# A change to a kernel

A Trainium2 kernel in raw Bass. Each change is traced through the code before it is run; then its result is given, and at the end why.

## The inputs

The reference program's inputs, by name, type and shape:

~~~text
x: float32 [6250, 128]
src: int32 [206250]
dst: int32 [206250]
edge_attr_128: float32 [206250, 128]
L0_gnn_w_self: float32 [128, 128]
L0_gnn_b_self: float32 [128]
L0_gnn_w_neigh: float32 [128, 128]
L0_gnn_b_neigh: float32 [128]
L1_gnn_u: float32 [64, 64]
L1_gnn_W1: float32 [256, 256]
L1_gnn_b1: float32 [256]
L1_gnn_W2: float32 [256, 256]
L1_gnn_b2: float32 [256]
L1_gnn_W3: float32 [448, 256]
L1_gnn_b3: float32 [256]
L1_gnn_W4: float32 [256, 128]
L1_gnn_b4: float32 [128]
L2_gnn_We: float32 [128, 128]
L2_gnn_be: float32 [128]
L2_gnn_W1: float32 [256, 128]
L2_gnn_b1: float32 [128]
L2_gnn_W2: float32 [128, 128]
L2_gnn_b2: float32 [128]
L3_gnn_W: float32 [128, 128]
L3_gnn_att_src: float32 [1, 4, 32]
L3_gnn_att_dst: float32 [1, 4, 32]
L3_gnn_bias: float32 [128]
L3_gnn_gamma: float32 [128]
L3_gnn_beta: float32 [128]
~~~

## The kernel

This version passes the check below. Parts that the changes do not touch are left out, as marked.

~~~python
from collections import namedtuple
from contextlib import ExitStack
import numpy as np
import concourse.bass as bass
from concourse import mybir
F32 = mybir.dt.float32
I32 = mybir.dt.int32
FR = mybir.dt.float32r
BF = mybir.dt.bfloat16
ALU = mybir.AluOpType
ACT = mybir.ActivationFunctionType
AX = mybir.AxisListType
P = 128
G = 4
BIG = 3.0e38
HROW = 132
HB = 136
S = 6
GT = P // S
SL = S * GT
# ... lines 21 to 23 left out
def plan(n_nodes, n_edges, n_rand):
    nb = -(-n_nodes // P)
# ... lines 26 to 46 left out
def tails(opens, offs, near, far):
    at, begun = {}, {}
    for p in sorted(opens):
        for b in opens[p]:
            begun[b] = max(p, begun.get(b - 1, -far) + near, begun.get(b - 2, -far) + far)
            for k, o in enumerate(offs):
                at.setdefault(begun[b] + o, []).append((b, k))
# ... lines 54 to 67 left out
        at, gone, before = self.at, self.gone, self.steps
# ... lines 69 to 73 left out
def build(nc, n_nodes, n_edges, n_rand, a, out):
    NB, NT, LO, HI, FIRST, LAST = plan(n_nodes, n_edges, n_rand)
    START, SIZE, B0, B1 = groups(NT, FIRST, LAST)
    NS = len(START)
    NG = NT // G
    NTP = -(-NT // P)
    NBP = NB * P
    NR1 = 9
    NR3 = 5
    BQ = 4
    POSTS, V3, A3 = 26, 23, 3
# ... lines 85 to 90 stand in the diff
    CB = 6
    NCB = -(-NB // CB)
    THIRD = -(-NB // 3)
    PARTS = [min(THIRD, NB - THIRD * k) for k in range(3)]
    NAT = 4
    SPLIT = 4097.0
    PIECE = next(n for n in range(2048, 0, -1) if NB * SL % n == 0)
    assert max(LAST[t] - FIRST[t] for t in range(NT)) <= 1 and max(B1[s] - B0[s] for s in range(NS)) <= 1
    END = [a + n - 1 for a, n in zip(START, SIZE)]
    GROUP = [s for s in range(NS) for _ in range(SIZE[s])]
    SLO = [min(s for s in range(NS) if B0[s] <= b <= B1[s]) for b in range(NB)]
    SHI = [max(s for s in range(NS) if B0[s] <= b <= B1[s]) for b in range(NB)]
    LASTS = {}
    for b in range(NB):
        LASTS.setdefault(SHI[b], []).append(b)
    ctx = ExitStack()
    with ctx:
        def sb(name, shape, dt=F32, c=ctx):
            return c.enter_context(nc.sbuf_tensor(name, shape, dt))
        def sem(name):
            return ctx.enter_context(nc.semaphore(name))
        def where(p):
            if p < NT:
                return GROUP[p], p - START[GROUP[p]], SIZE[GROUP[p]]
            return NS + (p - NT) // GT, (p - NT) % GT, GT
        def wide(s):
            return (B1[s] - B0[s] + 1) * P
        ptab = nc.dram_tensor("ptab", [NBP, 256], F32)
        ytab = nc.dram_tensor("ytab", [NBP, 128], F32)
        htab = nc.dram_tensor("htab", [NBP, HROW], F32)
# ... lines 121 to 126 left out
        slot = sb("slot", [P, NS * GT])
        node = sb("node", [P, NS])
        xs = sb("xs", [P, NB, P])
        hs = sb("hs", [P, NB, HB])
        nd = sb("nd", [P, NB, 4])
        am = sb("am", [P, 8])
        iob = sb("iob", [P, P], BF)
        ioc = sb("ioc", [P, S * NB], BF)
        iota = sb("iota", [P, 256])
# ... lines 136 to 142 stand in the diff
        onesb = sb("onesb", [P, P], BF)
        brow = sb("brow", [P, 7 * P], BF)
        onec = sb("onec", [P, 1])
        epsc = sb("epsc", [P, 1])
        wA = sb("wA", [P, 2, P])
# ... lines 148 to 173 left out
        held = sb("held", [P, ND, 384])
# ... lines 175 to 181 left out
        bank = [ctx.enter_context(nc.psum_tensor(f"bank{i}", [P, 512], F32)) for i in range(8)]
        A, SUM = bank[0:2], bank[2:4]
# ... lines 184 to 186 left out
        def slots_of(s, i):
            return oh[:, s % 2, SL * i:SL * i + SL]
        def slots_all(s):
            return oh[:, s % 2, :].rearrange("p (i c) -> p i c", c=SL + S)[:, :, 0:S]
        s_const = sem("s_const")
# ... lines 192 to 220 left out
        bias, brest = (hflat[:, 3 * NT + i * 7 * P:3 * NT + (i + 1) * 7 * P] for i in range(2))
# ... lines 222 to 224 left out
        WEIGHTS = [
# ... lines 226 to 238 left out
            (bias[:, 0:128], a["L0_b_self"].partition_broadcast(P)), (bneigh[:, :], a["L0_b_neigh"].partition_broadcast(P)),
            (bias[:, 128:384], a["L1_b1"].partition_broadcast(P)), (bias[:, 384:512], a["L1_b4"].partition_broadcast(P)),
            (bias[:, 512:640], a["L2_b2"].partition_broadcast(P)), (b3r[0:1, :], a["L1_b3"]),
# ... lines 242 to 249 left out
        def prep_pool(e):
            e.memset(ident[:, :], 0.0).then_inc(s_const, 1)
            e.wait_ge(s_const, 1)
            e.affine_select(out=ident[:, :], in_=ident[:, :], compare_op=ALU.not_equal, fill=1.0, base=0,
                            pattern=[[-1, P]], channel_multiplier=1).then_inc(s_const, 1)
            e.memset(onesb[:, :], 1.0).then_inc(s_const, 1)
            e.memset(onec[:, :], 1.0).then_inc(s_const, 1)
            e.memset(epsc[:, :], 1e-5).then_inc(s_const, 1)
            e.iota(iota[:, :], pattern=[[1, 256]], base=0, channel_multiplier=0,
                   allow_small_or_imprecise_dtypes=True).then_inc(s_const, 1)
            e.iota(npcol[:, :], pattern=[[-P, NB]], base=0, channel_multiplier=-1,
                   allow_small_or_imprecise_dtypes=True).then_inc(s_const, 1)
            e.iota(mid[:, :], pattern=[[1, S * NB]], base=-CMID, channel_multiplier=0,
                   allow_small_or_imprecise_dtypes=True).then_inc(s_mid, 1)
            e.memset(mine[:, :], 1.0).then_inc(s_const, 1)
            e.wait_ge(s_const, 8)
            e.affine_select(out=mine[:, :], in_=mine[:, :], compare_op=ALU.is_ge, fill=0.0, base=0,
                            pattern=[[-S, GT]], channel_multiplier=1).then_inc(s_const, 1)
            e.wait_ge(s_const, 9)
            e.affine_select(out=mine[:, :], in_=mine[:, :], compare_op=ALU.is_ge, fill=0.0, base=S - 1,
                            pattern=[[S, GT]], channel_multiplier=-1).then_inc(s_const, 1)
            e.iota(place[:, :], pattern=[[-S, GT]], base=0, channel_multiplier=1,
# ... lines 272 to 282 stand in the diff
            e.dma_start(d_head, a["dhead"].partition_broadcast(P)).then_inc(s_idx, 16)
            e.dma_start(ends[:, :, :], a["dends"]).then_inc(s_idx, 16)
            e.dma_start(d_nxt, a["nxtT"]).then_inc(s_idx, 16)
            e.dma_start(dslot[0:SL, :], a["dslots"]).then_inc(s_idx, 16)
            e.dma_start(sbase[:, :], a["gbase"].partition_broadcast(P)).then_inc(s_idx, 16)
# ... lines 288 to 292 left out
        def prep_vector(e):
            e.memset(slot[:, :], -1.0).then_inc(s_prep_v, 1)
            e.wait_ge(s_idx, 96)
            e.wait_ge(s_prep_v, 1)
            e.tensor_tensor(slot[:, 0:NT], d_cur, d_head, ALU.subtract).then_inc(s_prep_v, 1)
            e.tensor_tensor(span[:, 0, :], ends[:, 0, :], ends[:, 2, :], ALU.subtract).then_inc(s_prep_v, 1)
            e.tensor_tensor(span[:, 3, :], ends[:, 1, :], ends[:, 2, :], ALU.subtract).then_inc(s_prep_v, 1)
            e.tensor_tensor(span[:, 2, :], ends[:, 1, :], ends[:, 0, :], ALU.subtract).then_inc(s_prep_v, 1)
            e.wait_ge(s_prep_v, 4)
            e.tensor_tensor(span[:, 1, :], span[:, 3, :], ends[:, 3, :], ALU.subtract).then_inc(s_prep_v, 1)
            e.wait_ge(s_prep_v, 6)
            e.tensor_reduce(flag[:, 0:1], span[:, 0, :], AX.X, ALU.min).then_inc(s_prep_v, 1)
            e.tensor_reduce(flag[:, 1:2], span[:, 1, :], AX.X, ALU.max).then_inc(s_prep_v, 1)
            e.tensor_reduce(flag[:, 4:5], span[:, 2, :], AX.X, ALU.max).then_inc(s_prep_v, 1)
            e.tensor_tensor(tmp[:, :], d_nxt, d_cur, ALU.subtract).then_inc(s_prep_v, 1)
            e.wait_ge(s_prep_v, 10)
            e.tensor_reduce(flag[:, 2:3], tmp[:, :], AX.X, ALU.min).then_inc(s_prep_v, 1)
            e.wait_ge(s_prep_v, 11)
            e.tensor_tensor(tmp[:, 0:NT - 1], d_cur[:, 1:NT], d_cur[:, 0:NT - 1], ALU.subtract).then_inc(s_prep_v, 1)
            e.wait_ge(s_prep_v, 12)
            e.tensor_reduce(flag[:, 3:4], tmp[:, 0:NT - 1], AX.X, ALU.min).then_inc(s_prep_v, 1)
# ... lines 314 to 318 left out
            e.tensor_scalar(flag[:, 4:5], flag[:, 4:5], float(S), None, ALU.is_ge).then_inc(s_prep_v, 1)
            e.wait_ge(s_prep_v, 18)
            e.tensor_reduce(flag[:, 5:6], flag[:, 0:5], AX.X, ALU.add).then_inc(s_prep_v, 1)
            e.wait_ge(s_const, 12)
            e.tensor_tensor(place[:, :], place[:, :], mine[:, :], ALU.mult).then_inc(s_prep_v, 1)
            e.tensor_tensor(odd[:, 0:GT], odd[:, 0:GT], mine[:, :], ALU.mult).then_inc(s_prep_v, 1)
            e.wait_ge(s_prep_v, 21)
            e.tensor_reduce(small[:, 0:1], place[:, :], AX.X, ALU.add).then_inc(s_prep_v, 1)
# ... lines 327 to 384 left out
        def prep_scalar(e):
# ... lines 386 to 394 left out
            e.activation(brow[32:33, :], brest[32:33, :], ACT.Copy).then_inc(s_prep_a, 1)
            e.wait_ge(s_prep_t, 2)
            e.activation(w23[:, :, :], BT[:, :].rearrange("p (c n) -> p c n", c=2), ACT.Copy).then_inc(s_prep_a, 1)
            e.wait_ge(s_prep_t, 3)
            e.activation(wew[:, :], bank[2][:, 0:128], ACT.Copy).then_inc(s_prep_a, 1)
            e.wait_ge(s_prep_t, 4)
            e.activation(bew[:, :], bank[3][:, 0:128], ACT.Copy).then_inc(s_prep_a, 1)
            e.wait_ge(s_prep_t, 6)
            e.activation(cols[:, 4:6], bank[4][:, 0:2], ACT.Copy).then_inc(s_prep_a, 1)
# ... lines 404 to 411 left out
        def expected():
            s_eat = [sem(f"s_eat{i}") for i in range(NEA)]
            d0 = Dense(*(sem(f"s_{n}0") for n in Dense._fields))
            s_oh1, s_node1, s_sum1, s_kept1, s_add1, s_scaled1, s_sum3, s_kept3, s_add3 = (
                sem(f"s_{n}") for n in ("oh1", "node1", "sum1", "kept1", "add1", "scaled1", "sum3", "kept3", "add3"))
            s_ones0, s_mean0, s_turn0, s_turned0, s_lin0, s_norm0, s_root0, s_tx0, s_xT0, s_p0, s_pO0 = (
                sem(f"s_{n}0") for n in ("ones", "mean", "turn", "turned", "lin", "norm", "root", "tx", "xT", "p", "pO"))
            s_mean1, s_turn1, s_turned1, s_hid1, s_hidden1, s_lin1, s_norm1, s_root1, s_tx1, s_xT1, s_y1, s_yout1 = (
                sem(f"s_{n}1") for n in ("mean", "turn", "turned", "hid", "hidden", "lin", "norm", "root", "tx", "xT", "y",
                                         "yout"))
            s_store0 = [sem(f"s_store0_{i}") for i in range(2)]
            s_part2 = [sem(f"s_part2_{i}") for i in range(NAT)]
            s_split2, s_full2v, s_full2a, s_sum2, s_low2, s_kept2, s_node2, s_add2, s_clear2 = (
                sem(f"s_{n}2") for n in ("split", "full_v", "full_a", "sum", "low", "kept", "node", "add", "clear"))
            s_in2, s_turn2, s_hid2, s_lin2, s_norm2, s_root2, s_tx2, s_xT2, s_h2, s_hout2 = (
                sem(f"s_{n}2") for n in ("in", "turn", "hid", "lin", "norm", "root", "tx", "xT", "h", "hout"))
            v3, a3 = sem("s_post3_v"), sem("s_post3_a")
            s_ptab, s_htab, s_out = (sem(f"s_{n}") for n in ("ptab", "htab", "out"))
            s_mlp, s_edge, s_relu = (sem(f"s_{n}") for n in ("mlp", "edge", "relu"))
            l1 = ExitStack()
            ea = sb("ea", [P, NEA, G, P], c=l1)
            held1 = sb("held1", [P, NK, 2, 384], FR, c=l1)
            over1 = sb("over1", [P, 2, 384], c=l1)
            l1.close()
            o = NU * (P + 352) // 2
            gint, low, code = (hflat[:, o + 2 * GT * i:o + 2 * GT * (i + 1)].rearrange("p (u c) -> p u c", u=2)
# ... lines 438 to 459 stand in the diff
            denB = sb("denB", [P, BQ, 2, 4], c=l3)
            stB = sb("stB", [P, BQ, 6], c=l3)
            l3.close()
            gathering.close()
# ... lines 464 to 469 left out
            def view(n, w):
                return ring[:, 0:n * G * w].rearrange("p (n g f) -> p n g f", n=n, g=G)
# ... lines 472 to 475 left out
            ADJ = bank[1], bank[4], bank[5]
            AT = tuple(at0[:, i, :].rearrange("p (b c) -> p b c", c=SL) for i in range(2))
            rv3 = ring[:, 0:NR3 * GT * HROW].rearrange("p (t f) -> p t f", f=HROW)
            def landed1(gi):
                return s_row[gi % NR1], 64 * (gi // NR1 + 1)
            def landed3(s):
                return s_row3[s % NR3], 16 * sum(SIZE[w] for w in range(s % NR3, s + 1, NR3))
# ... lines 483 to 490 left out
            def slot_hots(e, s, s_oh, s_sum):
                if s >= 2:
                    e.wait_ge(s_sum, END[s - 2] + 1)
                e.tensor_tensor(slots_all(s), iota[:, 0:S].unsqueeze(1).broadcast_to([P, GT, S]),
                                slot[:, START[s]:START[s] + GT].unsqueeze(2).broadcast_to([P, GT, S]),
                                ALU.is_equal).then_inc(s_oh, 1)
            def node_hots(e, s, s_node, s_add, n, added):
                if s >= n:
                    e.wait_ge(s_add, added)
                e.tensor_scalar(oh2[0:SL, s % n, 0:wide(s)], iota[0:SL, 0:wide(s)], node[0:SL, s:s + 1], None,
                                ALU.is_equal).then_inc(s_node, 1)
# ... lines 502 to 516 left out
            def places(lag, offs, near, far):
                hots = {}
# ... lines 519 to 774 left out
            def scalar_post1(e, b, k):
# ... lines 776 to 782 left out
                elif k == 4:
# ... lines 784 to 786 left out
                    for m in range(2):
                        e.activation(hT[:, m, :], tail1(b)[:, m * P:(m + 1) * P], ACT.Relu, bias=cols[:, 4 + m:5 + m],
                                     scale=1.0).then_inc(s_hidden1, 1)
# ... lines 790 to 1023 left out
            def vector2(e):
                e.wait_ge(s_sum1, NT)
                e.wait_ge(s_add1, NB)
                for q in range(N2):
# ... lines 1028 to 1032 left out
                    if q - 1 in KEEPS2:
# ... lines 1034 to 1036 left out
                        e.tensor_tensor(h[:, 128:256], SUM[s % 2][0:SL, 0:128], h[:, 0:128], ALU.add).then_inc(s_kept2, 1)
# ... lines 1038 to 1041 left out
            def scalar2(e):
                e.wait_ge(s_sum1, NT)
                e.wait_ge(s_add1, NB)
                for q in range(N2):
                    for u in FULL2.get(q, []):
                        if not by_vector(u):
                            e.activation(*part_ready(e, u), ACT.Copy).then_inc(s_full2a, 1)
                    if q in KEEPS2:
                        s = KEEPS2[q]
                        e.wait_ge(s_sum2, 3 * s + 3)
                        if s >= ND:
                            e.wait_ge(s_add2, B1[s - ND] + 1)
                        e.activation(held[0:SL, s % ND, 0:128], SUM[s % 2][0:SL, 128:256], ACT.Copy).then_inc(s_low2, 1)
                    for b, k in W2.get(q, []):
                        scalar_post2(e, b, k)
            def tensor2(e):
                e.wait_ge(s_yout1, NB)
                for q in range(N2):
                    g, i, n = where(q)
                    for h in range(NB * i // n, NB * (i + 1) // n) if g < NS else ():
# ... lines 1062 to 1068 left out
                        m = e.matmul(SUM[g % 2][0:SL, 0:256], adj[:, u % 3, c * SL:c * SL + SL], yhl[:, h, :],
                                     start=h == 0, stop=h == NB - 1)
                        if c == PARTS[u % 3] - 1:
                            m.then_inc(s_sum2, 1)
                    for b in LASTS.get(ADDS2.get(q), []):
# ... lines 1074 to 1097 stand in the diff
                o = s % NR3 * GT + i
                return rv3[:, o:o + n, :]
            def chunk(s, i):
# ... lines 1101 to 1109 stand in the diff
                    for i in range(SIZE[s]):
                        if s >= NR3 and i % CH == 0:
                            e.wait_ge(s_sum3, chunk(s - NR3, i))
                        gather(e, rows3(s, i, 1)[:, 0, :], htab[:, :], START[s] + i).then_inc(landed3(s)[0], 16)
            def blocks3(q):
                return BQ * q, min(BQ, NB - BQ * q)
            def sync3(e):
                for q in range(NQ):
                    b, n = blocks3(q)
                    e.wait_ge(v3, V3 * (q + 1))
                    full = n if (b + n) * P <= n_nodes else n - 1
                    if full:
                        e.dma_start(out[b * P:(b + full) * P, :].rearrange("(b p) f -> p b f", p=P), rB[:, 0:full, :]).then_inc(
                            s_out, 16)
                    if full < n:
# ... lines 1125 to 1187 stand in the diff
                e.wait_ge(s_exp, g + 1)
                e.tensor_tensor(m, m, weights3(i, n).unsqueeze(3).broadcast_to([P, n, 4, 32]), ALU.mult).then_inc(s_weigh, 1)
            def vector_post3(e, q, j):
                b, n = blocks3(q)
                o = V3 * q
                X, acc, m, r3 = hs[:, b:b + n, :], accs[:, q % 2, 0:n, :, :], mB[:, 0:n, :], rB[:, 0:n, :]
# ... lines 1194 to 1198 left out
                def rows_of(i):
                    return l3b[:, i, :].unsqueeze(1).broadcast_to([P, n, P])
                if j == 0:
                    e.wait_ge(s_acc3, b + n)
                    e.tensor_tensor(z, X[:, :, 128:132], X[:, :, 132:136], ALU.add)
                    e.tensor_scalar(pen, acc[:, :, :, X2W - 1], 0.0, -BIG, ALU.is_equal, ALU.mult).then_inc(v3, 1)
                elif j == 1:
                    e.wait_ge(v3, o + 1)
                    e.scalar_tensor_tensor(out=m3[:, :, 0, :], in0=z, scalar=0.2, in1=z, op0=ALU.mult, op1=ALU.max)
                    e.tensor_tensor(m3[:, :, 1:3, :], acc[:, :, :, HROW:HROW + 4], pen.unsqueeze(3).broadcast_to([P, n, 2, 4]),
                                    ALU.add).then_inc(v3, 1)
                elif j == 2:
                    e.wait_ge(v3, o + 2)
                    e.tensor_reduce(top4, m3.rearrange("p b k h -> p b h k"), AX.X, ALU.max).then_inc(v3, 1)
                elif j == 3:
                    e.wait_ge(v3, o + 3)
                    e.tensor_tensor(m3, m3, top4.unsqueeze(2).broadcast_to([P, n, 3, 4]), ALU.subtract).then_inc(v3, 1)
# ... lines 1216 to 1218 left out
                elif j == 6:
                    e.wait_ge(a3, A3 * q + 1)
                    e.tensor_tensor(by_head(m), by_head(X[:, :, 0:128]), w[:, :, 0, :].unsqueeze(3).broadcast_to(h4), ALU.mult)
# ... lines 1222 to 1240 left out
                elif j == 11:
                    e.wait_ge(v3, o + 10)
                    e.tensor_tensor(by_head(m), by_head(m), d.unsqueeze(3).broadcast_to(h4), ALU.mult).then_inc(v3, 1)
# ... lines 1244 to 1259 left out
                elif j == 17 or j == 25:
# ... lines 1261 to 1263 left out
                    for i in range(n):
                        u = e.tensor_scalar(r3[:, i, :], m[:, i, :], mvB[:, i, 0:1], sdB[:, i, 1:2], ALU.subtract, ALU.mult)
# ... lines 1266 to 1275 left out
            def scalar_post3(e, q, j):
                n = blocks3(q)[1]
                if j == 5:
                    e.wait_ge(v3, V3 * q + 5)
                    e.activation(wB[:, 0:n, :, :], m3B[:, 0:n, :, :], ACT.Exp, bias=0.0, scale=1.0).then_inc(a3, 1)
                elif j == 15 or j == 23:
                    e.wait_ge(v3, V3 * q + (14 if j == 15 else 21))
                    e.activation(sdB[:, 0:n, 0], mvB[:, 0:n, 1], ACT.Sqrt, bias=epsc[:, 0:1]).then_inc(a3, 1)
# ... lines 1284 to 1324 stand in the diff
                            for i in range(2):
# ... lines 1326 to 1337 stand in the diff
                            if w >= 2 * BQ:
                                e.wait_ge(v3, V3 * (w // BQ - 2) + 8)
                            e.activation(accs[:, w // BQ % 2, w % BQ, :, :], A[w % 2][:, 0:2 * X2W].rearrange("p (s q) -> p s q", s=2),
                                         ACT.Copy).then_inc(s_acc3, 1)
                        for q, j in POST3.get(GT * u + k, []):
                            scalar_post3(e, q, j)
# ... lines 1344 to 1383 stand in the diff
                                o = (i - B0[c]) * P
# ... lines 1385 to 1399 stand in the diff
                block.sync(lambda e: [f(e) for f in (sync1, sync2, sync3)])
                block.vector(lambda e: [f(e) for f in (vector0, vector1, vector2, vector3)])
                block.scalar(lambda e: [f(e) for f in (scalar0, scalar1, scalar2, scalar3)])
                block.tensor(lambda e: [f(e) for f in (tensor0, tensor1, tensor2, tensor3)])
        def any_order():
            V, S, T, GP, D = nc.vector, nc.scalar, nc.tensor, nc.gpsimd, nc.sync
# ... lines 1406 to 1410 left out
            iob, ohg, oTg, away = (ring[:, 1024 + i * P:1024 + (i + 1) * P] for i in range(4))
# ... lines 1412 to 1415 left out
            x, h, d, am_ = xs[:, 0, :], hs[:, 0, :], nd[:, 0, :], am[:, :]
# ... lines 1417 to 1423 left out
            def copy(o, i):
                on(S).activation(o, i, ACT.Copy).then_inc(s_tick, 16)
# ... lines 1426 to 1436 left out
            def tr(o, i):
                on(T).transpose(o, i, ident[:, :]).then_inc(s_tick, 16)
            def norm(o, i):
                on(V).bn_stats(out=st[:, :], in_=i).then_inc(s_tick, 16)
                on(V).bn_aggr(out=mv[:, :], in_=st[:, :]).then_inc(s_tick, 16)
                on(S).activation(sd[:, 0:1], mv[:, 1:2], ACT.Sqrt, bias=epsc[:, 0:1]).then_inc(s_tick, 16)
# ... lines 1443 to 1471 left out
            def end1(b):
# ... lines 1473 to 1485 left out
                for m in range(2):
                    on(S).activation(hT[:, m, :], BO[:, m * P:(m + 1) * P], ACT.Relu, bias=cols[:, 4 + m:5 + m],
                                     scale=1.0).then_inc(s_tick, 16)
# ... lines 1489 to 1646 left out
def lay_out(inputs, n_nodes, n_edges, n_rand):
    nb, nt, lo, hi, first, last = plan(n_nodes, n_edges, n_rand)
# ... lines 1649 to 1657 left out
    dst = np.full(ep + 2, n_nodes, np.int32)
    dst[0] = -1
# ... lines 1660 to 1707 left out
~~~

## The check

Each version is built for the chip and then run in the instruction-level simulator with its race detector on. The run must end, and the outputs must be finite and agree with the reference within bounds. A version can fail by a data race, a semaphore race, a deadlock, NaN or inf, wrong values, a read of memory that it has not written, or a refusal by the build. The simulator fills memory that was never written with NaN and refuses most reads of bytes that still belong to an earlier tile.

## Change 1, to the kernel above

~~~diff
--- before.py
+++ after.py
@@ -85,6 +85,7 @@
     RING = max(NR3 * GT * HROW, NR1 * G * 384)
     NEA = 5
     ND = 5
+    NH = 4
     NK = 4
     NU = 8
     CMID = S * NB // 2
@@ -136,7 +137,6 @@
         npcol = sb("npcol", [P, NB])
         oh2 = sb("oh2", [P, ND, 256], FR)
         oh2f = oh2[:, :, :].bitcast(F32)
-        sel = sb("sel", [G * GT, 4, SL])
         mine = sb("mine", [P, GT])
         par = sb("par", [P, 3])
         ident = sb("ident", [P, P])
@@ -272,11 +272,6 @@
                    allow_small_or_imprecise_dtypes=True).then_inc(s_const, 1)
             e.iota(odd[:, :], pattern=[[0, -(-GT // 2)], [1, 2]], base=0, channel_multiplier=0,
                    allow_small_or_imprecise_dtypes=True).then_inc(s_const, 1)
-            e.memset(sel[:, :, :], 0.0).then_inc(s_const, 1)
-            e.wait_ge(s_const, 13)
-            s4 = sel[:, :, :].rearrange("q h (i j) -> q h i j", j=S)
-            e.affine_select(out=s4, in_=s4, compare_op=ALU.not_equal, fill=1.0, base=0,
-                            pattern=[[-1, 4], [-4, GT], [0, S]], channel_multiplier=1).then_inc(s_const, 1)
             e.memset(brow[:, :], 0.0).then_inc(s_clear, 1)
         def prep_sync(e):
             e.dma_start(d_cur, a["dstT"]).then_inc(s_idx, 16)
@@ -438,22 +433,27 @@
                                for i in range(3))
             gint = gint.bitcast(I32)
             l3 = ExitStack()
-            hots = sb("hots", [P, GT, S], c=l3)
-            pk = sb("pk", [P, GT, 4], c=l3)
+            hots = sb("hots", [P, NH, GT, S], c=l3)
+            away = sb("away", [P, NH, GT, S], c=l3)
             ohT = sb("ohT", [P, 2, P], c=l3)
-            away = sb("away", [P, P], c=l3)
-            rT = sb("rT", [G * GT, P], c=l3)
-            tops = sb("tops", [P, 4, P], c=l3)
+            o2T = sb("o2T", [P, 2, SL], c=l3)
+            quad = sb("quad", [P, 4], c=l3)
+            mask = sb("mask", [P, 4, P], c=l3)
+            turned = sb("turned", [P, 16, 32], c=l3)
+            back = mask[:, :, :].rearrange("p h (k r) -> p (h k) r", r=32)
+            peak, half, peaks = (sb(n, [P, 16], c=l3) for n in ("peak", "half", "peaks"))
+            other, most = (sb(n, [P, 16], c=l3) for n in ("other", "most"))
             top = sb("top", [P, 4], c=l3)
-            o2T = sb("o2T", [P, 2, SL], c=l3)
-            lim = sb("lim", [P, 8], c=l3)
+            lim = sb("lim", [P, 4], c=l3)
             used = sb("used", [P, 1], c=l3)
-            wide8 = sb("wide8", [P, GT, 8], c=l3)
+            dsts = sb("dsts", [P, 4, 4], c=l3)
+            wide4 = sb("wide4", [P, GT, 4], c=l3)
             x2 = sb("x2", [P, 4, 2, X2W], c=l3)
-            zt = sb("zt", [P, GT, 4], c=l3)
+            zt = sb("zt", [P, 2, GT, 4], c=l3)
             zl = sb("zl", [P, GT, 4], c=l3)
             accs = sb("accs", [P, 2, BQ, 2, X2W], c=l3)
-            mB, rB = (sb(n, [P, BQ, P], c=l3) for n in ("mB", "rB"))
+            mB, rB = (held[:, :, :].rearrange("p n c -> p (n c)")[:, i * BQ * P:(i + 1) * BQ * P].rearrange(
+                "p (b f) -> p b f", f=P) for i in range(2))
             m3B, wB = (sb(n, [P, BQ, 3, 4], c=l3) for n in ("m3B", "wB"))
             zB, topB, dB = (sb(n, [P, BQ, 4], c=l3) for n in ("zB", "topB", "dB"))
             penB, sdB, mvB = (sb(n, [P, BQ, 2], c=l3) for n in ("penB", "sdB", "mvB"))
@@ -1074,24 +1074,23 @@
                         add_nodes(e, b, 128, 128, s_node2, s_kept2, 1, s_in2, 1, s_add2)
                     for b, k in W2.get(q, []):
                         tensor_post2(e, b, k)
-            L3A, L3B, L3G, L3C = 1, 2, 3, 4
-            LAG3 = 4
+            L3D, L3A, L3G, L3C = 1, 2, 3, 4
             CH = 7
             CW = [sum(-(-n // CH) for n in SIZE[0:s]) for s in range(NS + 1)]
             NQ = -(-NB // BQ)
             ACC3, POST3 = {}, {}
             for b in range(NB):
-                ACC3.setdefault(GT * (SHI[b] + L3C) + 20, []).append(b)
+                ACC3.setdefault(GT * (SHI[b] + L3C) + 18, []).append(b)
             begun = 0
             for q in range(NQ):
-                begun = max(GT * (SHI[min(BQ * q + BQ, NB) - 1] + L3C) + 22, begun + 3 * POSTS)
+                begun = max(GT * (SHI[min(BQ * q + BQ, NB) - 1] + L3C) + 20, begun + 3 * POSTS)
                 for j in range(POSTS):
                     POST3.setdefault(begun + 3 * j, []).append((q, j))
             N3 = -(-(max(POST3) + 1) // GT)
-            s_pack, s_hot, s_turn, s_away, s_copied, s_spread, s_tops, s_top, s_lim, s_wide, s_logit_in, s_logit, s_exp, s_weigh = (
-                sem(f"s_{n}") for n in ("pack", "hot", "turn", "away", "copied", "spread", "tops", "top", "lim", "wide", "logit_in",
-                                        "logit", "exp", "weigh"))
-            s_acc3 = sem("s_acc3")
+            s_hot, s_away, s_turn, s_copied, s_dst, s_wide, s_ad, s_mask, s_peak, s_top, s_lim, s_pick, s_logit, s_exp, s_weigh = (
+                sem(f"s_{n}") for n in ("hot", "away", "turn", "copied", "dst", "wide", "ad", "mask", "peak", "top", "lim",
+                                        "pick", "logit", "exp", "weigh"))
+            s_acc3, s_top0 = sem("s_acc3"), sem("s_quad")
             def odd_from(s):
                 return START[s] % 2
             def rows3(s, i, n):
@@ -1101,9 +1100,15 @@
                 return CW[s] + min(i // CH + 1, CW[s + 1] - CW[s])
             def weights3(o, n):
                 return bank[6][:, 0:4 * GT].rearrange("p (t h) -> p t h", h=4)[:, o:o + n, :]
-            def logits3(m):
-                return bank[7][:, 16:16 + 8 * GT].rearrange("p (t q) -> p t q", q=8)[:, 0:m, :]
-            DST3 = slice(508, 512)
+            def dst_slots(s):
+                return bank[5][0:SL, 4 * (s % 2):4 * (s % 2) + 4]
+            def dst_edges(s, n):
+                o = 4 * GT * (s % 2)
+                return bank[7][:, o:o + 4 * GT].rearrange("p (t h) -> p t h", h=4)[:, 0:n, :]
+            def by_tile(x, n):
+                return x[:, :, 0:S * n].rearrange("p h (t j) -> p h t j", j=S)
+            def each_head(x, n):
+                return x[:, 0:n, :].unsqueeze(1).broadcast_to([P, 4, n, S])
             def pool3(e):
                 e.wait_ge(s_htab, 16 * NB)
                 for s in range(NS):
@@ -1125,63 +1130,119 @@
                         t = n_nodes - (b + full) * P
                         e.dma_start(out[(b + full) * P:n_nodes, :], rB[0:t, full, :]).then_inc(s_out, 16)
                 e.wait_ge(s_out, 16 * (NQ + 1 if blocks3(NQ - 1)[1] > 1 and NBP > n_nodes else NQ))
-            def front3(e, a, k):
+            def before3(e, p, k):
                 if k == 1:
+                    if p >= NH:
+                        e.wait_ge(s_turn, p - NH + 1)
+                    e.tensor_tensor(hots[:, p % NH, :, :], iota[:, 0:S].unsqueeze(1).broadcast_to([P, GT, S]),
+                                    slot[:, START[p]:START[p] + GT].unsqueeze(2).broadcast_to([P, GT, S]),
+                                    ALU.is_equal).then_inc(s_hot, 1)
+                    if p >= ND:
+                        e.wait_ge(s_add3, p - ND + 1)
+                    e.tensor_scalar(oh2[0:SL, p % ND, 0:wide(p)], iota[0:SL, 0:wide(p)], node[0:SL, p:p + 1], None,
+                                    ALU.is_equal).then_inc(s_hot, 1)
+                elif k == 3:
+                    e.wait_ge(s_hot, 2 * p + 1)
+                    e.tensor_scalar(away[:, p % NH, :, :], hots[:, p % NH, :, :], 1.0, BIG, ALU.subtract, ALU.mult).then_inc(
+                        s_away, 1)
+            def dst3(e, d, k):
+                if k == 6:
+                    e.wait_ge(s_dst, d + 1)
+                    if d:
+                        e.wait_ge(s_ad, d)
+                    e.tensor_copy(dsts[0:SL, d % 4, :], dst_slots(d)).then_inc(s_wide, 1)
+                    e.tensor_tensor(wide4[0:SL, :, :], mine[0:SL, :].unsqueeze(2).broadcast_to([SL, GT, 4]),
+                                    dst_slots(d).unsqueeze(1).broadcast_to([SL, GT, 4]), ALU.mult).then_inc(s_wide, 1)
+            def most3(e, a, k):
+                n = SIZE[a]
+                if k == 0:
+                    e.wait_ge(s_away, a + 1)
+                    e.wait_ge(*landed3(a))
+                    e.tensor_tensor(by_tile(mask, n), rows3(a, 0, n)[:, :, 128:132].rearrange("p t h -> p h t").unsqueeze(
+                        3).broadcast_to([P, 4, n, S]), each_head(away[:, a % NH, :, :], n), ALU.add).then_inc(s_mask, 1)
+                elif k == 1:
+                    e.wait_ge(s_mask, a + 2)
+                    e.transpose(turned[:, :, :], back).then_inc(s_peak, 1)
+                elif k == 2:
+                    e.wait_ge(s_peak, 8 * a + 1)
+                    e.tensor_reduce(peak[:, :], turned[:, :, :], AX.X, ALU.max).then_inc(s_peak, 1)
+                elif k == 3:
+                    e.wait_ge(s_peak, 8 * a + 2)
+                    e.tensor_copy(other[0:64, :], peak[64:128, :]).then_inc(s_peak, 1)
+                elif k == 4:
+                    e.wait_ge(s_peak, 8 * a + 3)
+                    e.tensor_tensor(half[0:64, :], peak[0:64, :], other[0:64, :], ALU.max).then_inc(s_peak, 1)
+                elif k == 5:
+                    e.wait_ge(s_peak, 8 * a + 4)
+                    e.tensor_copy(most[0:32, :], half[32:64, :]).then_inc(s_peak, 1)
+                elif k == 6:
+                    e.wait_ge(s_peak, 8 * a + 5)
+                    e.tensor_tensor(peaks[0:32, :], half[0:32, :], most[0:32, :], ALU.max).then_inc(s_peak, 1)
+                elif k == 7:
+                    e.wait_ge(s_peak, 8 * a + 6)
+                    e.tensor_copy(peaks[32:64, :], peaks[0:32, :]).then_inc(s_peak, 1)
+                elif k == 8:
+                    e.wait_ge(s_peak, 8 * a + 7)
+                    e.tensor_copy(peaks[64:128, :], peaks[0:64, :]).then_inc(s_peak, 1)
+            def slots3(e, a, k):
+                x = x2[0:SL, a % 4, :, :]
+                if k == 9:
+                    e.wait_ge(s_peak, 8 * a + 8)
+                    e.tensor_tensor(other[0:SL, :].rearrange("p (h k) -> p h k", k=4),
+                                    peaks[0:SL, :].rearrange("p (h k) -> p h k", k=4),
+                                    quad[0:SL, :].unsqueeze(1).broadcast_to([SL, 4, 4]), ALU.mult).then_inc(s_top, 1)
+                elif k == 10:
+                    e.wait_ge(s_top, 2 * a + 1)
+                    e.tensor_reduce(top[0:SL, :], other[0:SL, :].rearrange("p (h k) -> p h k", k=4), AX.X, ALU.add).then_inc(
+                        s_top, 1)
+                elif k == 11:
+                    e.wait_ge(s_top, 2 * a + 2)
+                    e.wait_ge(s_wide, 2 * a + 1)
+                    e.tensor_tensor(lim[0:SL, :], dsts[0:SL, a % 4, :], top[0:SL, :], ALU.add)
+                    e.tensor_scalar(used[0:SL, :], top[0:SL, 0:1], -1e38, None, ALU.is_gt).then_inc(s_lim, 1)
+                elif k == 12:
+                    e.wait_ge(s_lim, 3 * a + 1)
+                    e.scalar_tensor_tensor(out=lim[0:SL, :], in0=lim[0:SL, :], scalar=0.2, in1=lim[0:SL, :],
+                                           op0=ALU.mult, op1=ALU.max)
+                    if a >= 4:
+                        e.wait_ge(s_add3, a - 3)
+                    e.tensor_scalar(x[:, :, HROW + 4], par[0:SL, odd_from(a):odd_from(a) + 2], used[0:SL, 0:1], None,
+                                    ALU.mult).then_inc(s_lim, 1)
+                elif k == 13:
+                    e.wait_ge(s_lim, 3 * a + 2)
+                    e.tensor_tensor(x[:, :, HROW:HROW + 4], lim[0:SL, :].unsqueeze(1).broadcast_to([SL, 2, 4]),
+                                    x[:, :, HROW + 4:HROW + 5].broadcast_to([SL, 2, 4]), ALU.mult).then_inc(s_lim, 1)
+            def logits3(e, a, k):
+                n = SIZE[a]
+                tb = by_tile(mask, n)
+                if k == 9:
+                    e.wait_ge(s_peak, 8 * a + 8)
+                    e.transpose(back, peaks[:, :].unsqueeze(2).broadcast_to([P, 16, 32])).then_inc(s_pick, 1)
+                elif k == 10:
+                    e.wait_ge(s_pick, 3 * a + 1)
+                    e.tensor_tensor(tb, tb, each_head(hots[:, a % NH, :, :], n), ALU.mult).then_inc(s_pick, 1)
+                elif k == 11:
+                    e.wait_ge(s_pick, 3 * a + 2)
+                    e.tensor_reduce(zt[:, 1, 0:n, :].rearrange("p t h -> p h t"), tb, AX.X, ALU.add).then_inc(s_pick, 1)
+                elif k == 12:
+                    e.wait_ge(s_ad, a + 1)
+                    e.tensor_tensor(zt[:, 0, 0:n, :], dst_edges(a, n), rows3(a, 0, n)[:, :, 128:132], ALU.add)
+                    e.wait_ge(s_pick, 3 * a + 3)
+                    e.tensor_tensor(zt[:, 1, 0:n, :], zt[:, 1, 0:n, :], dst_edges(a, n), ALU.add).then_inc(s_logit, 1)
+                elif k == 13:
+                    e.wait_ge(s_logit, 3 * a + 1)
+                    e.scalar_tensor_tensor(out=zt[:, :, 0:n, :], in0=zt[:, :, 0:n, :], scalar=0.2, in1=zt[:, :, 0:n, :],
+                                           op0=ALU.mult, op1=ALU.max).then_inc(s_logit, 1)
+                elif k == 14:
+                    e.wait_ge(s_logit, 3 * a + 2)
                     if a:
-                        e.wait_ge(s_turn, a)
-                    e.tensor_tensor(hots[:, :, :], iota[:, 0:S].unsqueeze(1).broadcast_to([P, GT, S]),
+                        e.wait_ge(s_exp, a)
+                    e.tensor_tensor(zl[:, 0:n, :], zt[:, 0, 0:n, :], zt[:, 1, 0:n, :], ALU.subtract).then_inc(s_logit, 1)
+                elif k == 15:
+                    if a >= 2:
+                        e.wait_ge(s_sum3, CW[a - 1])
+                    e.tensor_tensor(slots_all(a), iota[:, 0:S].unsqueeze(1).broadcast_to([P, GT, S]),
                                     slot[:, START[a]:START[a] + GT].unsqueeze(2).broadcast_to([P, GT, S]), ALU.is_equal)
-                    if a >= ND:
-                        e.wait_ge(s_add3, a - ND + 1)
-                    e.tensor_scalar(oh2[0:SL, a % ND, 0:wide(a)], iota[0:SL, 0:wide(a)], node[0:SL, a:a + 1], None,
-                                    ALU.is_equal).then_inc(s_hot, 1)
-                elif k == 16:
-                    e.wait_ge(s_spread, a + 1)
-                    e.wait_ge(s_away, a + 1)
-                    e.tensor_tensor(tops[0:SL, :, :], bank[5][0:SL, :].rearrange("p (h e) -> p h e", h=4),
-                                    away[0:SL, :].unsqueeze(1).broadcast_to([SL, 4, P]), ALU.add).then_inc(s_tops, 1)
-                elif k == 17:
-                    e.wait_ge(s_tops, a + 1)
-                    e.tensor_reduce(top[0:SL, :], tops[0:SL, :, :], AX.X, ALU.max).then_inc(s_top, 1)
-            def middle3(e, b, k):
-                m, x = SIZE[b], x2[0:SL, b % 4, :, :]
-                if k == 0:
-                    e.wait_ge(s_spread, b + 1)
-                    e.wait_ge(s_top, b + 1)
-                    e.tensor_tensor(lim[0:SL, 4:8], bank[4][0:SL, DST3], top[0:SL, :], ALU.add)
-                    e.tensor_copy(lim[0:SL, 0:4], bank[4][0:SL, DST3])
-                    e.tensor_scalar(used[0:SL, :], top[0:SL, 0:1], -1e38, None, ALU.is_gt).then_inc(s_lim, 1)
-                elif k == 1:
-                    e.wait_ge(s_lim, 2 * b + 1)
-                    e.scalar_tensor_tensor(out=lim[0:SL, 4:8], in0=lim[0:SL, 4:8], scalar=0.2, in1=lim[0:SL, 4:8],
-                                           op0=ALU.mult, op1=ALU.max)
-                    if b >= 4:
-                        e.wait_ge(s_add3, b - 3)
-                    e.tensor_scalar(x[:, :, HROW + 4], par[0:SL, odd_from(b):odd_from(b) + 2], used[0:SL, 0:1], None,
-                                    ALU.mult).then_inc(s_lim, 1)
-                elif k == 2:
-                    e.wait_ge(s_lim, 2 * b + 2)
-                    e.tensor_tensor(wide8[0:SL, :, :], mine[0:SL, :].unsqueeze(2).broadcast_to([SL, GT, 8]),
-                                    lim[0:SL, :].unsqueeze(1).broadcast_to([SL, GT, 8]), ALU.mult)
-                    e.tensor_tensor(x[:, :, HROW:HROW + 4], lim[0:SL, 4:8].unsqueeze(1).broadcast_to([SL, 2, 4]),
-                                    x[:, :, HROW + 4:HROW + 5].broadcast_to([SL, 2, 4]), ALU.mult).then_inc(s_wide, 1)
-                elif k == 10:
-                    e.wait_ge(s_logit_in, b + 1)
-                    e.tensor_tensor(zt[:, 0:m, :], logits3(m)[:, :, 0:4], rows3(b, 0, m)[:, :, 128:132], ALU.add).then_inc(s_logit, 1)
-                elif k == 11:
-                    e.wait_ge(s_logit, 3 * b + 1)
-                    if b:
-                        e.wait_ge(s_exp, b)
-                    e.scalar_tensor_tensor(out=zl[:, 0:m, :], in0=zt[:, 0:m, :], scalar=0.2, in1=zt[:, 0:m, :], op0=ALU.mult,
-                                           op1=ALU.max).then_inc(s_logit, 1)
-                elif k == 12:
-                    e.wait_ge(s_logit, 3 * b + 2)
-                    e.tensor_tensor(zl[:, 0:m, :], zl[:, 0:m, :], logits3(m)[:, :, 4:8], ALU.subtract).then_inc(s_logit, 1)
-                elif k == 18:
-                    if b >= 2:
-                        e.wait_ge(s_sum3, CW[b - 1])
-                    e.tensor_tensor(slots_all(b), iota[:, 0:S].unsqueeze(1).broadcast_to([P, GT, S]),
-                                    slot[:, START[b]:START[b] + GT].unsqueeze(2).broadcast_to([P, GT, S]), ALU.is_equal)
             def weigh3(e, g, i):
                 n = min(CH, SIZE[g] - i)
                 m = rows3(g, i, n)[:, :, 0:128].rearrange("p g (h c) -> p g h c", h=4)
@@ -1284,41 +1345,43 @@
             def vector3(e):
                 e.wait_ge(s_hout2, NB)
                 e.wait_ge(s_clear2, 1)
+                e.memset(mask[:, :, :], 0.0)
+                e.memset(quad[:, :], 0.0).then_inc(s_mask, 1)
+                e.wait_ge(s_mask, 1)
+                for k in range(4):
+                    m = e.memset(quad[32 * k:32 * k + 32, k:k + 1], 1.0)
+                m.then_inc(s_top0, 1)
+                e.wait_ge(s_top0, 1)
                 for u in range(N3):
-                    a, b, g = u - L3A, u - L3B, u - L3G
+                    d, a = u - L3D, u - L3A
                     for k in range(GT):
-                        if 0 <= g < NS and k % 4 == 0 and CH * (k // 4) < SIZE[g]:
-                            weigh3(e, g, CH * (k // 4))
                         if 0 <= a < NS:
-                            front3(e, a, k)
-                        if 0 <= b < NS:
-                            middle3(e, b, k)
+                            most3(e, a, k)
+                            logits3(e, a, k)
+                            slots3(e, a, k)
+                        if u < NS:
+                            before3(e, u, k)
+                        if 0 <= d < NS:
+                            dst3(e, d, k)
                         for q, j in POST3.get(GT * u + k, []):
                             vector_post3(e, q, j)
+                        if 0 <= a < NS and k >= GT - 3 and CH * (k + 3 - GT) < SIZE[a]:
+                            weigh3(e, a, CH * (k + 3 - GT))
             def scalar3(e):
                 for u in range(N3):
-                    a, b, c = u - L3A, u - L3B, u - L3C
+                    a, c = u - L3A, u - L3C
                     for k in range(GT):
-                        if 0 <= a < NS and k == 0:
-                            e.wait_ge(*landed3(a))
-                            if a:
-                                e.wait_ge(s_turn, a)
-                            e.activation(pk[:, 0:SIZE[a], :], rows3(a, 0, SIZE[a])[:, :, 128:132], ACT.Copy).then_inc(s_pack, 1)
-                        if 0 <= a < NS and k == 8:
-                            nb = B1[a] - B0[a] + 1
-                            e.wait_ge(s_turn, a + 1)
-                            if a >= 2:
-                                e.wait_ge(s_logit_in, a - 1)
-                            e.activation(ohT[0:SL, a % 2, :], bank[4][0:SL, 0:P], ACT.Copy)
-                            if a:
-                                e.wait_ge(s_tops, a)
-                            e.activation(away[0:SL, :], bank[4][0:SL, 0:P], ACT.Copy, bias=-BIG, scale=BIG).then_inc(s_away, 1)
-                            if a:
-                                e.wait_ge(s_spread, a)
-                            e.activation(rT[0:4 * SIZE[a], :], bank[4][0:4 * SIZE[a], P:2 * P], ACT.Copy)
+                        if u < NS and k == 8:
+                            nb = B1[u] - B0[u] + 1
+                            e.wait_ge(s_turn, u + 1)
+                            if u >= 2:
+                                e.wait_ge(s_ad, u - 1)
+                            e.activation(ohT[0:SL, u % 2, :], bank[4][0:SL, 0:P], ACT.Copy)
+                            if u:
+                                e.wait_ge(s_dst, u)
                             e.activation(o2T[:, 0:nb, :], bank[4][:, 2 * P:2 * P + nb * SL].rearrange("p (b q) -> p b q", b=nb),
                                          ACT.Copy).then_inc(s_copied, 1)
-                        if 0 <= c < NS and k == 12:
+                        if 0 <= c < NS and k == 5:
                             e.wait_ge(s_sum3, CW[c + 1])
                             if c >= 4:
                                 e.wait_ge(s_add3, c - 3)
@@ -1326,12 +1389,12 @@
                                 o = odd_from(c) + i
                                 e.activation(x2[0:SL, c % 4, i, 0:HROW], SUM[c % 2][0:SL, 0:HROW], ACT.Copy, bias=0.0,
                                              scale=par[0:SL, o:o + 1]).then_inc(s_kept3, 1)
-                        if 0 <= b < NS and k == 14:
-                            e.wait_ge(s_logit, 3 * b + 3)
-                            if b:
-                                e.wait_ge(s_weigh, CW[b])
-                            e.activation(weights3(0, SIZE[b]), zl[:, 0:SIZE[b], :], ACT.Exp, bias=0.0, scale=1.0)
-                            e.activation(rows3(b, 0, SIZE[b])[:, :, 128:132], zl[:, 0:SIZE[b], :], ACT.Exp, bias=0.0,
+                        if 0 <= a < NS and k == 16:
+                            e.wait_ge(s_logit, 3 * a + 3)
+                            if a:
+                                e.wait_ge(s_weigh, CW[a])
+                            e.activation(weights3(0, SIZE[a]), zl[:, 0:SIZE[a], :], ACT.Exp, bias=0.0, scale=1.0)
+                            e.activation(rows3(a, 0, SIZE[a])[:, :, 128:132], zl[:, 0:SIZE[a], :], ACT.Exp, bias=0.0,
                                          scale=1.0).then_inc(s_exp, 1)
                         for w in ACC3.get(GT * u + k, []):
                             e.wait_ge(s_add3, SHI[w] + 1)
@@ -1344,40 +1407,34 @@
             def tensor3(e):
                 e.wait_ge(s_hout2, NB)
                 for u in range(NS + L3C + 1):
-                    a, b, c = u - L3A, u - L3B, u - L3C
+                    d, g, c = u - L3D, u - L3G, u - L3C
                     for k in range(GT):
-                        if 0 <= a < NS and k == 4:
-                            n = SIZE[a]
-                            e.wait_ge(s_hot, a + 1)
-                            e.wait_ge(s_pack, a + 1)
-                            if a:
-                                e.wait_ge(s_copied, a)
-                                e.wait_ge(s_lim, 2 * (a - 1) + 1)
-                            e.transpose(bank[4][0:SL, 0:P], hots[:, :, :].rearrange("p i j -> p (i j)"), ident[:, :])
-                            e.transpose(bank[4][0:4 * n, P:2 * P], pk[:, 0:n, :].rearrange("p i h -> p (i h)"), ident[:, :])
-                            for i in range(B1[a] - B0[a] + 1):
-                                m = e.matmul(bank[4][:, 2 * P + i * SL:2 * P + (i + 1) * SL], oh2f[0:SL, a % ND, i * P:(i + 1) * P],
-                                             ident[0:SL, 0:SL], start=True, stop=True)
+                        if u < NS and k == 4:
+                            e.wait_ge(s_hot, 2 * u + 2)
+                            if u:
+                                e.wait_ge(s_copied, u)
+                            e.transpose(bank[4][0:SL, 0:P], hots[:, u % NH, :, :].rearrange("p i j -> p (i j)"), ident[:, :])
+                            for i in range(B1[u] - B0[u] + 1):
+                                m = e.transpose(bank[4][:, 2 * P + i * SL:2 * P + (i + 1) * SL],
+                                                oh2f[0:SL, u % ND, i * P:(i + 1) * P], ident[0:SL, 0:SL])
                             m.then_inc(s_turn, 1)
-                        if 0 <= b < NS and k == 5:
-                            e.wait_ge(s_wide, b + 1)
-                            if b:
-                                e.wait_ge(s_logit, 3 * b)
-                            e.matmul(bank[7][:, 16:16 + 8 * GT], ohT[0:SL, b % 2, :], wide8[0:SL, :, :].rearrange("p t q -> p (t q)"),
-                                     start=True, stop=True).then_inc(s_logit_in, 1)
-                        if 0 <= a < NS and k == 9:
-                            n = SIZE[a]
-                            e.wait_ge(s_copied, a + 1)
-                            if a:
-                                e.wait_ge(s_tops, a)
-                            for h in range(4):
-                                e.matmul(bank[5][0:SL, h * P:(h + 1) * P], sel[0:4 * n, h, :], rT[0:4 * n, :], start=True, stop=True)
-                            for i in range(B0[a], B1[a] + 1):
-                                m = e.matmul(bank[4][0:SL, DST3], o2T[:, i - B0[a], :], hs[:, i, 132:136], start=i == B0[a],
-                                             stop=i == B1[a])
-                            m.then_inc(s_spread, 1)
-                        if 0 <= c < NS and k == 14:
+                        if 0 <= d < NS and k == 2:
+                            e.wait_ge(s_copied, d + 1)
+                            if d >= 2:
+                                e.wait_ge(s_wide, 2 * (d - 1))
+                            for i in range(B0[d], B1[d] + 1):
+                                m = e.matmul(dst_slots(d), o2T[:, i - B0[d], :], hs[:, i, 132:136], start=i == B0[d],
+                                             stop=i == B1[d])
+                            m.then_inc(s_dst, 1)
+                        if 0 <= d < NS and k == 11:
+                            e.wait_ge(s_wide, 2 * d + 2)
+                            if d >= 2:
+                                e.wait_ge(s_logit, 3 * (d - 2) + 1)
+                            e.matmul(bank[7][:, 4 * GT * (d % 2):4 * GT * (d % 2) + 4 * GT], ohT[0:SL, d % 2, :],
+                                     wide4[0:SL, :, :].rearrange("p t h -> p (t h)"), start=True, stop=True).then_inc(s_ad, 1)
+                        if 0 <= c < NS and k == 12:
                             e.wait_ge(s_kept3, 2 * c + 2)
+                            e.wait_ge(s_lim, 3 * c + 3)
                             for i in range(B0[c], B1[c] + 1):
                                 if c == SLO[i] and i >= 2:
                                     e.wait_ge(s_acc3, i - 1)
@@ -1385,15 +1442,14 @@
                                 m = e.matmul(A[i % 2][:, 0:2 * X2W], oh2f[0:SL, c % ND, o:o + P], x2[0:SL, c % 4, :, :].rearrange(
                                     "p s q -> p (s q)"), start=c == SLO[i], stop=c == SHI[i])
                             m.then_inc(s_add3, 1)
-                        g, i = divmod(GT * (u - L3G) + k - LAG3, GT)
-                        if 0 <= g < NS and i < SIZE[g]:
-                            if i % CH == 0:
-                                e.wait_ge(s_weigh, chunk(g, i))
-                            if i == 0 and g >= 2:
+                        if 0 <= g < NS and k < SIZE[g]:
+                            if k % CH == 0:
+                                e.wait_ge(s_weigh, chunk(g, k))
+                            if k == 0 and g >= 2:
                                 e.wait_ge(s_kept3, 2 * (g - 1))
-                            m = e.matmul(SUM[g % 2][0:SL, 0:HROW], slots_of(g, i), rows3(g, i, 1)[:, 0, :], start=i == 0,
-                                         stop=i == SIZE[g] - 1)
-                            if i % CH == CH - 1 or i == SIZE[g] - 1:
+                            m = e.matmul(SUM[g % 2][0:SL, 0:HROW], slots_of(g, k), rows3(g, k, 1)[:, 0, :], start=k == 0,
+                                         stop=k == SIZE[g] - 1)
+                            if k % CH == CH - 1 or k == SIZE[g] - 1:
                                 m.then_inc(s_sum3, 1)
             with nc.Block() as block:
                 block.gpsimd(lambda e: [f(e) for f in (pool0, pool1, pool2, pool3)])
~~~

### Trace

1. Hunks in order.
 - Constants: `NH = 4`.
 - `sel` goes, with its memset, wait and affine_select (two `s_const` increments).
 - l3 buffers: `hots`, `away` get NH slots; new `quad`, `mask` (aliased as `back`), `turned`, `peak/half/peaks/other/most`, `dsts`, `wide4`; `zt` doubled; `mB`, `rB` become views of `held`.
 - Schedule: lags `L3D, L3A, L3G, L3C = 1, 2, 3, 4`, new semaphores, ACC3 and POST3 moved by two steps.
 - Views `dst_slots` (bank 5) and `dst_edges` (bank 7), each with two halves by parity.
 - front3/middle3 become before3, dst3, most3, slots3, logits3 on VectorE.
 - vector3, scalar3 and tensor3 loops rewritten.

2. `s_const`. The increments left are ident 2, onesb, onec, epsc, iota, npcol (7), mine memset 8, two selects 9 and 10, place 11, odd 12. The printed `e.wait_ge(s_const, 12)` is met. Another wait on it lies in left-out lines.

3. Aliases and space. `held` is 5*384 = 1920 floats per partition; the two views take 0:512 and 512:1024. `s_hout2` at NB ends phase 2 before vector3 writes there. sel, tops, rT, mB and rB free more than mask and turned add, so no space sum is needed.

4. New operands. `mask` is zeroed whole before the first `e.transpose(turned, back)`, so columns 126:128 and tiles past `n` are finite. 32x32 blocks give turned[32q+r, hk, c] = back[32q+c, hk, r]; the X reduction gives the maximum per slot and quadrant. The steps 64→0, 32→0 and the copies to 32 and 64 fold and replicate it. Both inputs of `half` and of `peaks` start at partition 0, so the different-quadrant hang of the Trainium skill's VectorE page does not arise. `quad` picks k = p//32, which is slot p. The second transpose puts the slot's peak back under every edge; multiplying by `hots` and adding over j yields the edge's own peak. -BIG*0 is -0, and unused slots get `used` = 0. The values hold. The Trainium skill does not say whether a stride-0 transpose input is accepted.

5. Counts. `s_peak`: eight per group (k = 1..8), waits 8a+1..8a+8. `s_mask`: 1 from the memset, then a+2. `s_lim`: three per group, tensor waits 3c+3. `s_logit`: three per group, at k = 12, 13, 14; scalar waits 3a+3. `s_hot`: two per group; tensor waits 2u+2, away waits 2p+1. `s_wide`: two per group; dsts is 2d+1, wide4 is 2d+2. All agree.

6. Could the loops block? At u: tensor k=2 needs `s_copied` u (scalar u-1); vector k=6 needs that matmul; tensor k=11 needs vector k=6; scalar k=8 needs tensor k=4, and `s_dst` u from tensor k=2. Scalar k=16 needs vector k=14; vector k=18 needs scalar k=16. Group g's sums at tensor u=g+3 need `s_weigh` from vector u=g+2. before3 at u=5 needs `s_add3` 1, tensor u=4 k=12, which needs scalar u=4 k=5 and thus `s_sum3` from tensor u=3. No cycle appears.

7. Reused buffers. hots[p%4] waits `s_turn` p-3, so group p-4 has been transposed. ohT[u%2] waits `s_ad` u-1, o2T waits `s_dst` u, wide4 waits `s_ad` d, x2 waits `s_add3` a-3, and slots_all waits `s_sum3` CW[a-1], the chunks of groups 0..a-2. Each covers the last reader on another engine.

8. Bank 5. Tensor writes `dst_slots(d)` at u=d+1, k=2, with a wait of only 2(d-1), which covers group d-2. Can it meet VectorE reading `dst_slots(d-1)` in the same bank? For d=1: group 0's reads end at `s_wide` 2. Tensor had already executed, at u=1 k=11, `e.wait_ge(s_wide, 2 * d + 2)` with d=0, which is 2. In general the earlier wait was for 2d, so the reads come first; the bank is safe.

9. Bank 7. `dst_edges(s)` lies at columns 0:84 or 84:168 of one bank, on 128 partitions. Tensor writes group d at u=d+1, k=11, after `s_wide` 2d+2 and, for d>=2, `s_logit` 3*(d-2)+1. VectorE reads group a at u=a+2, k=12. Take d=1, a=0, both at u=2. Tensor waits `s_wide` 4, incremented by VectorE at u=2, k=6; no `s_logit` wait applies. VectorE then goes to k=12 and reads `dst_edges(0, n)` twice after `e.wait_ge(s_ad, a + 1)`, value 1, met by group 0's matmul at u=1. Does anything order group 1's matmul against those reads? The next `s_ad` wait on VectorE is dst3 for d=2, at u=3. `s_pick` and `s_logit` are VectorE's own. Tensor's group 1 matmul needs only the k=6 increment. The two are unordered.

10. A middle trip, d=5: tensor waits `s_wide` 12 and `s_logit` 10, which is group 3's read. VectorE reads group 4 in bank 7 at the same u=6, needing only `s_ad` 5. Unordered again. The last write, d=NS-1, overlaps the read of group NS-2 likewise.

11. Do disjoint columns close it? The Trainium skill's PSUM page says a TensorE write and a VectorE read in one bank and quadrant collide even at different addresses, and tells authors to guard by bank. The removed code kept that: the turn into bank 4 columns 0:508 waited `s_lim` 2*(a-1)+1, the reader of columns 508:512, and the old bank 7 matmul waited `s_logit` 3b. The new wait allows one group of slack inside a single bank.

12. Remaining banks. Bank 4: transposes wait `s_copied` u, scalar waits `s_turn`. Bank 6: exp waits `s_weigh` CW[a]. SUM and A alternate whole banks, with `s_kept3` and `s_acc3` waits. These close.

13. Weighing. Counts, values and progress hold on the printed lines. The one open pair is TensorE's write of bank 7 for group d against VectorE's read of group d-1, unordered from d=1 on. In time the matmul would probably finish before k=12, so only a detector that works by ordering and by bank would report it. The forecast is a PSUM bank conflict; a pass remains possible if bytes alone are compared.

Verdict before the run: it fails with a data race (chance of passing: 40 in 100).

### Result

The version failed with a data race.

~~~text
PsumBankConflict: PSUM bank conflict (core 0): DVE READ(bank7) and the earlier PE WRITE(bank7) both use PSUM bank 7, partitions 0-31, and nothing orders them: the earlier instruction is PE instruction #14682 and engine DVE is only synchronized with PE instructions through #14678.
Prior Instruction I-61145 :  PE Matmult wait:S[s_wide]>=4 out=[dt.float32@bank7_set+84:[[512, 128], [1, 84]]] in=[dt.float32@wide4_set:[[84, 126], [1, 84]], dt.float32@ohT_set+128:[[256, 126], [1, 128]]] start_tensor_calc=True stop_tensor_calc=True tile_size=(128, 128) tile_position=(0, 0)  update:S[s_ad]++1
Current Instruction I-25028 : DVE TensorTensor wait:S[s_ad]>=1 out=[dt.float32@zt_set:[[168, 128], [1, 84]]] in=[dt.float32@bank7_set:[[512, 128], [1, 84]], dt.float32@ring_set+128:[[13860, 128], [132, 21], [1, 4]]] op=AluOpType.add 
~~~

## Trying a fix

Steps 9 to 11 found it: PE I-61145, `s_wide` 4, is group 1's write at column 84; DVE I-25028, `s_ad` 1, is group 0's read of bank 7. The write must wait for `s_logit` `3 * (d - 1) + 1`. Bank 5 already has its order.

~~~diff
--- before.py
+++ after.py
@@ -1429,6 +1429,6 @@
                         if 0 <= d < NS and k == 11:
                             e.wait_ge(s_wide, 2 * d + 2)
-                            if d >= 2:
-                                e.wait_ge(s_logit, 3 * (d - 2) + 1)
+                            if d:
+                                e.wait_ge(s_logit, 3 * (d - 1) + 1)
                             e.matmul(bank[7][:, 4 * GT * (d % 2):4 * GT * (d % 2) + 4 * GT], ohT[0:SL, d % 2, :],
                                      wide4[0:SL, :, :].rearrange("p t h -> p (t h)"), start=True, stop=True).then_inc(s_ad, 1)
~~~

The second bank 7 read of group d-1 carries the awaited `s_logit` increment, and VectorE order covers the first read. That read, at k=12 of the same u, needs `s_ad` d from the previous u and nothing TensorE issues after k=11, so no cycle appears. Counts and space stay unchanged. What remains is a fault the early stop hid, such as wrong values from the two transposes or a left-out wait; a pass is likelier. Chance of passing: 80 in 100.

The patched version passed the check.

The pass bears out the added order: group d's write of bank 7 now follows group d-1's reads; the patched version was not run on a chip. The wait cures the fault. It gives up the overlap that the two column halves of bank 7 were meant to allow, so the halves no longer add slack there. Bank 5 needed no edit. The forecast's doubts about the two transposes and the left-out waits did not come true in the simulator.

## Why change 1 failed

The deciding rule is the bank rule, which the message applies in the simulator: same bank and partitions, unordered. The Trainium skill's PSUM page gives it for the chip: TensorE and VectorE on one bank and quadrant collide even at disjoint columns, with an error and wrong data. Before the change the matmul's wait for `s_logit` 3b put group b-1's reads first. By that page a chip would be harmed whenever the two accesses overlap; not run.

The trace in hindsight. The forecast was right. Steps 9 and 11 decided it and hold: one named the pair, the other supplied the bank rule. Step 4's `used` = 0 for unused slots holds only in tiles below `n`: k=0 rewrites only columns 0:S*n of `mask`, so where `SIZE` is below `GT` the later columns hold zeros or values that come from an earlier group, and `used` can be 1 there; the patched version passed with that. The result settles step 13's doubt: the detector does go by ordering and by bank. That the matmul would finish before k=12 was a guess about timing and stays open. Step 8's reading of bank 5 stands: TensorE's earlier wait reaches 2d, and the patched version passed with those lines as they were. Step 4's stride-0 transpose input, left open, is also in the patched version, which passed in the simulator. Step 2 left the `s_const` wait in left-out lines undecided; the pass shows that it does not block.

To carry over. When a change double-buffers by columns inside one PSUM bank and relaxes the writer's wait by one group, check that the write of group d is still ordered after another engine's reads of group d-1, because the collision rule counts bank and quadrant and not bytes.
